# A change to a kernel

A Trainium2 kernel in raw Bass. Each change is traced through the code before it is run; then its result is given, and at the end why.

## The inputs

From the reference program:

~~~python
kernel_name = 'mk_xattn_ffn_d2_seqx_r8_b73f66'
~~~

The reference program's inputs, by name, type and shape:

~~~text
x: float32 [4, 512, 128]
ctx_1024: float32 [4, 154, 128]
mask_Bx1x1xS2_ik0: int32 [4, 1, 1, 154]
L0_xattn_ln1_w: float32 [128]
L0_xattn_ln1_b: float32 [128]
L0_xattn_ln2_w: float32 [128]
L0_xattn_ln2_b: float32 [128]
L0_xattn_Wq: float32 [128, 1024]
L0_xattn_Wkv: float32 [128, 2048]
L0_xattn_Wo: float32 [1024, 128]
L0_ffn_Wr: float32 [128, 8]
L0_ffn_br: float32 [8]
L0_ffn_Wd: float32 [8, 128, 16]
L0_ffn_bd: float32 [8, 16]
L0_ffn_Wu: float32 [8, 16, 128]
L0_ffn_bu: float32 [8, 128]
L1_xattn_Wq: float32 [128, 128]
L1_xattn_bq: float32 [128]
L1_xattn_Wk: float32 [128, 128]
L1_xattn_bk: float32 [128]
L1_xattn_Wv: float32 [128, 128]
L1_xattn_bv: float32 [128]
L1_xattn_Wo: float32 [128, 128]
L1_xattn_bo: float32 [128]
L1_ffn_router_w: float32 [128, 8]
L1_ffn_w1: float32 [8, 128, 352]
L1_ffn_v1: float32 [8, 128, 352]
L1_ffn_w2: float32 [8, 352, 128]
L1_ffn_bias: float32 [128]
~~~

## The kernel

This version passes the check below. Parts that the changes do not touch are left out, as marked.

~~~python
from contextlib import ExitStack
import numpy as np
import concourse.bass as bass
from concourse import mybir
F32 = mybir.dt.float32
F32R = mybir.dt.float32r
BF16 = mybir.dt.bfloat16
I32 = mybir.dt.int32
ALU = mybir.AluOpType
ACT = mybir.ActivationFunctionType
AX = mybir.AxisListType
P = 128
B, S, D = 4, 512, 128
C = 154
CT = C - P
TOK = B * S
NT = TOK // P
QT = S // P
H0, DH0 = 16, 64
PAIRS = H0 // 2
KV0 = C + S
NK = -(-KV0 // P)
KT = NK - 1
KTAIL = KV0 - KT * P
TAIL = KT * P
KC, KO, KH = 334, 332, 333
KW = TAIL + 32
KX = TAIL + 64
# ... lines 29 to 37 left out
UNITS0 = PAIRS * B
VP = 4
VN = VP * P
GROUPS = UNITS0 // VP
RING = 12
STEPS = UNITS0 * QT
# ... lines 44 to 60 left out
TAILS = G1 * CT
# ... lines 62 to 85 left out
def tail_constants():
    p = np.arange(P)
    own = (p[:, None] // CT == p[None, :] // 32) & (p[:, None] < TAILS)
    return own.astype(np.float32)
# ... lines 90 to 96 left out
def values_of(s):
    u, n = divmod(s, QT)
    g, i = divmod(u, VP)
# ... lines 100 to 106 left out
def rounds_of(s):
# ... lines 108 to 110 left out
    if u + 1 >= UNITS0:
# ... lines 112 to 121 left out
def side_of(s):
    u, n = divmod(s, QT)
    b, i = divmod(u, PAIRS)
# ... lines 125 to 143 left out
def build(nc, a, out):
    with ExitStack() as ctx:
        def sb(name, shape, dt=F32):
            return ctx.enter_context(nc.sbuf_tensor(name, shape, dt))
        def sem(name):
            return ctx.enter_context(nc.semaphore(name))
        ps = ctx.enter_context(nc.psum_tensor("ps", [P, 8, 512], F32))
        flat_ps = ps[:].rearrange("p b k -> p (b k)")
        consts = sb("consts", [P, C_ALL])
        ident = consts[:, C_IDENT:C_IDENT + P]
        expert_less_8 = consts[:, C_EXP:C_EXP + E]
        expert_of_row = consts[0:E, C_SEL:C_SEL + P]
        group_of_row = consts[:, C_GROUP:C_GROUP + G1]
        low_slots = consts[:, C_LOW:C_LOW + 2]
        fixed_rows = consts[:, C_FIXED:C_FIXED + 2]
        identb = sb("identb", [P, P], BF16)
        neg_place = sb("neg_place", [1, P], BF16)
        x = sb("x", [P, NT, D])
        xn = sb("xn", [P, NT, D])
        stats = sb("stats", [P, B * LN, 6])
        mv = sb("mv", [P, B * LN, 2])
        sd = sb("sd", [P, B * LN])
        rstd = sb("rstd", [P, B * LN])
        ctxT = sb("ctxT", [P, B, C])
        kvc = sb("kvc", [P, B, C])
        cols = sb("cols", [P, 5])
        rows = sb("rows", [P, 2, D])
        wd = sb("wd", [P, E, R])
        wu = sb("wu", [P, D])
        wr0 = sb("wr0", [P, E])
        wr1 = sb("wr1", [P, E])
        br = sb("br", [P, E])
# ... lines 176 to 190 stand in the diff
        nmax = sb("nmax", [P, 3, 2])
        den = sb("den", [P, 3, 2])
        rdn = sb("rdn", [P, 2, 2, QT])
        pT = sb("pT", [P, 2, 2 * KT + 2, S])
        big = sb("big", [P, RING, S])
        flat_prob = prob[:].rearrange("p s h k -> p (s h k)")
        turned_x, hidden = kvf[:, 0:S], kvc[:].rearrange("p b c -> p (b c)")[:, 0:S]
        wT = kvf[0:E, 0:S]
        adapter_routing = [kvf[:, S + i * QT * E:S + (i + 1) * QT * E].rearrange("p (t e) -> p t e", e=E) for i in range(6)]
        adapter_wgt = adapter_routing[5]
        red = sb("red", [P, NT])
        wsum = sb("wsum", [P, NT])
        adapter_red = red[:, 0:QT]
        flat_big = pT[:].rearrange("p s k q -> p (s k q)")
        used = {"n": 0}
        def carve(*shape):
            n = int(np.prod(shape))
            v = flat_big[:, used["n"]:used["n"] + n]
            used["n"] += n
            names = "abcd"[:len(shape)]
            if len(shape) == 1:
                return v
            return v.rearrange(f"p ({' '.join(names)}) -> p {' '.join(names)}", **dict(zip(names, shape)))
        used["n"] = (2 * KT + 2) * S
        ctx_in = carve(B, 2, D)
        ctxn = carve(B, 2, D)
        mask_r = carve(B, C).bitcast(I32)
        valid_r = carve(B, C)
        wraw = big[:].rearrange("p j q -> p (j q)")[:, (RING * S - PAIRS * 3 * P):].rearrange(
            "p (j k m) -> p j k m", j=PAIRS, k=3)
        used["n"] = 0
        vm = carve(2, GH, D)
        vt = carve(2, GH, D)
        q_full = carve(S)
        q_high = carve(S)
        k_full = carve(C)
        k_high = carve(C)
        k_slots = carve(C)
        cT = carve(P + TAILS)
        o_raw = carve(2, S)
# ... lines 231 to 236 stand in the diff
        second = sb("second", [P, 11 * D])
        flat_second = second[:]
        slots_2 = sb("slots_2", [P, GH, S + G1 * C], F32R)
        rest_of_v0 = sb("rest_of_v0", [P, 2 * NK * VN - 11 * D - GH * (S + G1 * C)])
        q_slots = slots_2[:, :, 0:S]
        k_diag = slots_2[:, :, S:S + G1 * C].rearrange("p h (g c) -> p h g c", g=G1)
        used["n"] = (2 * KT + 2) * S
        probm = carve(2, G1, S)
        probt = carve(2, S)
        wq1 = flat_second[:, 0:4 * D].rearrange("p (h m) -> p h m", h=GH)
        wk1 = flat_second[:, 4 * D:8 * D].rearrange("p (h m) -> p h m", h=GH)
        wv1 = flat_second[:, 8 * D:9 * D]
        bv1 = flat_second[:, 9 * D:10 * D]
        own_group = flat_second[:, 10 * D:11 * D]
        flat_w2 = flat_prob[:, 0:E * NF * D]
        w2_all = flat_w2.rearrange("p (e j d) -> p e j d", e=E, j=NF)
        flat_xn = xn[:].rearrange("p t d -> p (t d)")
        raw_experts = [flat_xn[:, 0:FF], flat_xn[:, FF:2 * FF]]
        flat_experts = rounded[:, 0:2 * E * FF]
# ... lines 256 to 262 stand in the diff
        xnT = flat_big0[:, 2 * TOK:3 * TOK]
        n_rows = CHOICES * HT * ROW
        rows_out = flat_big0[:, 0:n_rows].rearrange("p (k t c) -> p k t c", k=CHOICES, t=HT)
        row_in = flat_xn[:, 0:RB * ROW].rearrange("p (r c) -> p r c", r=RB)
        route_consts = flat_big0[:, n_rows:n_rows + R_ALL]
        assert n_rows + R_ALL <= 2 * TOK and RB * ROW <= NT * D
        earlier_rows = route_consts[:, R_EARLIER:R_EARLIER + P]
        all_rows = route_consts[:, R_ONES:R_ONES + P]
        steps_of_128 = route_consts[:, R_STEPS:R_STEPS + E]
        earlier_experts = route_consts[:, R_FIRST:R_FIRST + 2 * E * E].rearrange("p (a b) -> p a b", b=E)
        tile_no = route_consts[0:1, R_TILE:R_TILE + TILES]
        places = route_consts[:, R_PLACES:R_ALL].bitcast(I32).rearrange("p (k t) -> p k t", k=CHOICES)
        x_high = rounded[:, 2 * E * FF:2 * E * FF + 2 * P].rearrange("p (i s) -> p i s", i=2)
        x_low = rounded[:, 2 * E * FF + 2 * P:2 * E * FF + 4 * P].rearrange("p (i s) -> p i s", i=2)
        used["n"] = 0
        gg = carve(2, F)
        hid = carve(2, F)
        hidT = carve(2, NF * P)
        y_out = carve(YB, D)
        y_in = flat_big[:, (2 * KT + 2) * S:(2 * KT + 2) * S + 2 * CHOICES * S].rearrange(
            "p (i k t d) -> p i k t d", i=2, k=CHOICES, d=D)
        flat_kvc = kvc[:].rearrange("p b c -> p (b c)")
        route_n = [0]
        def small(*shape):
            n = int(np.prod(shape))
# ... lines 288 to 290 left out
            names = "abc"[:len(shape)]
            return v if len(shape) == 1 else v.rearrange(f"p ({' '.join(names)}) -> p {' '.join(names)}",
                                                         **dict(zip(names, shape)))
        hot = small(CHOICES, HT, E)
        lg, gate, g2, eq = (small(HT, E) for _ in range(4))
        slot_of, spread8 = small(HT, E), small(E, E)
        red8, n_tiles, slot_base = small(HT), small(E), small(E)
        first_last = small(2 * E)
        slots = small(CHOICES, HT).bitcast(I32)
        tile_expert = small(ALL_TILES).bitcast(I32)
        scans = [kvf[:, i * (HT + 4) * E:(i + 1) * (HT + 4) * E].rearrange("p (t e) -> p t e", e=E) for i in range(3)]
        n_scan = 3 * (HT + 4) * E
        scan_pads = kvf[:, 0:n_scan].rearrange("p (i t e) -> p i t e", i=3, e=E)[:, :, 0:4, :]
        wide = kvf[:, n_scan:n_scan + CHOICES * HT * E].rearrange("p (k t e) -> p k t e", k=CHOICES, t=HT)
        wider = kvf[0:1, n_scan:n_scan + TILES * E].rearrange("p (t e) -> p t e", e=E)
        earlier_tiles = kvf[:, n_scan + TILES * E:n_scan + TILES * E + 2 * E * E].rearrange("p (a b) -> p a b", b=E)
        assert n_scan + TILES * E + 2 * E * E <= KX
        sums = nc.dram_tensor("sums", (UNITS0, 2, S), F32).ap()
        x_rows = nc.dram_tensor("x_rows", (SLOTS, ROW), F32).ap()
        y_rows = nc.dram_tensor("y_rows", (CHOICES * TOK + SLOTS, D), F32).ap()
        valid_m = sb("valid_m", [P, 2, B])
        any_valid = sb("any_valid", [P, B])
        mcol = sb("mcol", [P, B, 4])
        neg_row = sb("neg_row", [1, B, C], BF16)
# ... lines 315 to 321 stand in the diff
            q1_proj q1_split q1_slots kv1_proj k1_split k1_slots k1_diag v1_zero v1_dve v1_pool
            max1 max1_taken rows1 q1_max s1 s1_taken pv1 o1_copied turned o_scaled backed oT_copied wo1 x3_done
            bo_added w_split xr_done xr_copied lg_done logit_ready gate_exp scan_done cn_done cn_taken
            rows_doubled slots_ready table_ready rows_spread bias_added
            x_turned x_hi x_lo g_done v_done gelu_done h_done h_turned hT_copied down_done y_done
            y_loaded0 y_loaded1 y_loaded2 y_loaded3 acc_done
            out_stored""".split() + [f"row_in{i}" for i in range(RB)] + [f"sent{i}" for i in range(YB)]
        s = {n: sem(n) for n in names}
        dve_n = [0]
        def link(eng, ins):
            dve_n[0] += 1
            ins.then_inc(s["dve_step"], 1)
            eng.wait_ge(s["dve_step"], dve_n[0])
        pr_no = {("q", 0, 0): 0, ("k", 0, 0): 1, ("k", 0, 1): 2}
        side_no, v_no, v_taken = {}, {}, {"v_act": 0, "v_dve": 0}
        for step in range(STEPS):
            for r, numbers, name in ((rounds_of(step), pr_no, "v_act"), (side_of(step), side_no, "v_dve")):
                if r is not None:
                    numbers[r] = len(numbers)
                    if r[0] == "v":
                        v_taken[name] += 1
                        v_no[r] = (name, v_taken[name])
        kb_order = []
        for u in range(-3, UNITS1):
# ... lines 346 to 357 left out
        def wait_taken(eng, kind, w, c):
            name, n = {"q": ("q_lo", w + 1), "k": ("k_lo", 2 * w + c + 1), "v": v_no.get((kind, w, c)),
                       "wo": ("wo_added", QT * w + c + 1), "xt": ("kvf_ready", w + 1), "xa": ("xa_done", w + 1),
# ... lines 361 to 365 left out
        T0, T1, PVB, PR = 4, 5, 6, 7
# ... lines 367 to 371 left out
        def _(sp):
# ... lines 373 to 379 left out
            for n, name in enumerate(["L0_xattn_ln1_w", "L0_xattn_ln1_b", "L0_xattn_ln2_w", "L0_xattn_ln2_b",
# ... lines 381 to 383 left out
            for n, name in enumerate(["L1_xattn_bo", "L1_ffn_bias"]):
# ... lines 385 to 401 left out
            sp.wait_ge(s["pool_step"], 1)
# ... lines 403 to 408 left out
            def spread_inverse(u):
# ... lines 410 to 413 left out
                if u > 1:
                    sp.wait_ge(s["o_done"], u - 1)
                for h in range(2):
                    sp.dma_start(pT[DH0 * h:DH0 * h + DH0, u % 2, 2 * KT + 1, :], sums[u, h, :].partition_broadcast(DH0)
                                 ).then_inc(s["inv_loaded"], 16)
            for u in range(UNITS0 - VP + 1):
                spread_inverse(u)
            sp.wait_ge(s["pv_done"], UNITS0 - VP)
# ... lines 422 to 430 left out
            for u in range(UNITS0 - VP + 1, UNITS0):
                spread_inverse(u)
            sp.wait_ge(s["pv_done"], UNITS0)
            w1, v1, w2 = a["L1_ffn_w1"], a["L1_ffn_v1"], a["L1_ffn_w2"]
            for j, (f0, fn) in enumerate(F_TILES):
# ... lines 436 to 439 left out
            for e in range(E):
                if e > 1:
                    sp.wait_ge(s["w_split"], 2 * (e - 1))
                for n, w in enumerate((w1, v1)):
# ... lines 444 to 478 left out
        def _(pe):
            mm = nc.tensor.matmul
            tr = nc.tensor.transpose
            def context_transposes(b, bank):
                for k, src in enumerate((ctxn, ctx_in)):
# ... lines 484 to 486 left out
            def values(g, kt, bank):
                b, pair = divmod(g * VP, PAIRS)
                pairs = slice(pair, pair + VP)
                if g > 1 and kt == 0:
                    pe.wait_ge(s["pv_done"], VP * (g - 1))
                if b == 0:
                    pe.wait_ge(s["ws_split"], 3 * (pair + VP))
                k = slice(kt * P, (kt + 1) * P) if kt < KT else slice(TAIL, KX)
                return three_pass(ps[0:k.stop - k.start, bank, :].rearrange("p (j m) -> p j m", j=VP),
                                  kvh[:, b % 2, k], kvl[:, b % 2, k], ws[:, pairs, 0, 2, :], ws[:, pairs, 1, 2, :])
            def three_pass(o, w_high, w_low, x_high, x_low):
                mm(o, w_high, x_high, start=True, stop=False)
                mm(o, w_high, x_low, start=False, stop=False)
                return mm(o, w_low, x_high, start=False, stop=True)
            def projection(kind, w, c):
                b, pair = divmod(w, PAIRS) if kind != "v" else (0, 0)
# ... lines 503 to 505 left out
                if pair == 0 and kind == "q":
                    pe.wait_ge(s["kv_split"], 2 * b + 2)
                if b == 0 and kind == "q":
                    pe.wait_ge(s["ws_split"], 3 * pair + 3)
                xh, xl = kvh[:, b % 2, :], kvl[:, b % 2, :]
                if kind == "q":
                    last = three_pass(ps[:, PR, :], ws[:, pair, 0, 0, :], ws[:, pair, 1, 0, :], xh[:, C:KV0], xl[:, C:KV0])
                elif kind == "k":
                    k = slice(0, KC) if c == 0 else slice(KC, KV0)
                    last = three_pass(ps[:, PR, 0:k.stop - k.start], ws[:, pair, 0, 1, :], ws[:, pair, 1, 1, :],
                                      xh[:, k], xl[:, k])
                else:
                    last = values(w, c, PR)
                last.then_inc(s["pr_done"], 1)
            def side(kind, w, c):
# ... lines 521 to 525 left out
                elif kind == "wo":
                    if c == 0:
                        pe.wait_ge(s["params_loaded"], 16 * N_PARAMS)
                    pe.wait_ge(s["o_done"], PAIRS * (w + 1))
                    for j in range(PAIRS):
                        last = mm(ps[:, T1, 0:P], big[:, (PAIRS * w + j) % RING, c * P:(c + 1) * P], wo0[:, j, :],
                                  start=(j == 0), stop=(j == PAIRS - 1))
# ... lines 533 to 538 left out
                last.then_inc(s["side_done"], 1)
            def adapter_round(kind, c):
                if kind in ("xa", "xb"):
                    pe.wait_ge(s["ln1_ready" if kind == "xa" else "ln2_ready"], c + 1)
                    for t in range(QT):
                        last = tr(ps[:, T1, t * P:(t + 1) * P], xn[:, QT * c + t, :], ident)
                elif kind == "lo":
                    pe.wait_ge(s["xa_done"], c + 1)
                    for t in range(QT):
                        last = mm(ps[:, T1, t * E:(t + 1) * E], turned_x[:, t * P:(t + 1) * P], wr0[:], start=True, stop=True)
                elif kind == "hd":
                    last = mm(ps[:, T1, :], wd[:].rearrange("p e r -> p (e r)"), turned_x, start=True, stop=True)
                elif kind == "wt":
                    pe.wait_ge(s["aw_done"], c + 1)
                    for t in range(QT):
                        last = tr(ps[0:E, T1, t * P:(t + 1) * P], adapter_wgt[:, t, :], ident)
                elif kind == "wb":
                    pe.wait_ge(s["wT_done"], c + 1)
                    last = mm(ps[:, T1, :], expert_of_row, wT, start=True, stop=True)
                else:
                    pe.wait_ge(s["hw_done"], c + 1)
                    for t in range(QT):
                        o = ps[:, T1, t * P:(t + 1) * P]
                        mm(o, hidden[:, t * P:(t + 1) * P], wu[:], start=True, stop=False)
                        last = mm(o, wT[:, t * P:(t + 1) * P], bu[:], start=False, stop=True)
                return last
            def scores(t):
                u, n = divmod(t, QT)
# ... lines 567 to 583 stand in the diff
                    pe.wait_ge(s["ev2"], t)
                if h == 1 and t > 0:
                    pe.wait_ge(s["ev1"], t)
                for k in range(QT):
                    last = tr(ps[:, T0 + h, k * P:(k + 1) * P], prob[:, t % 3, h, k * P:(k + 1) * P], ident)
                last.then_inc(s["t1_done" if h else "t0_done"], 1)
            def turn_rest(t):
                pe.wait_ge(s["ev0"], t + 1)
                pe.wait_ge(s["n_done"], 2 * t + 2)
                for h in range(2):
                    tr(ps[:, T0, h * P:(h + 1) * P], prob[:, t % 3, h, QT * P:TAIL], ident)
                tr(ps[0:DH0, T0, 2 * P:3 * P], prob_tail[:, t % 3, :], ident).then_inc(s["t2_done"], 1)
            def pv(u, part):
                if part == 0:
                    pe.wait_ge(s["ev0"], QT * u + QT)
                    pe.wait_ge(s["ev1"], QT * u + QT)
                    if u > 0:
                        pe.wait_ge(s["o_done"], u)
                if part == 2:
                    pe.wait_ge(s["ev2"], QT * u + QT)
                for k in ((0, 1), (2,), (3, 4), (5,))[part]:
                    if u % VP == 0:
                        wait_taken(pe, "v", u // VP, k)
                    for h in range(2):
                        i = QT * h + k if k < QT else (2 * QT + h if k == QT else 2 * KT)
                        last = mm(ps[DH0 * h:DH0 * h + DH0, PVB, :], v0[:, u // VP % 2, k, P * (u % VP) + DH0 * h:P * (u % VP) + DH0 * h + DH0],
                                  pT[:, u % 2, i, :], start=(k == 0), stop=(k == KT))
                if part == 3:
                    last.then_inc(s["pv_done"], 1)
            def q1_proj(y):
# ... lines 614 to 620 left out
                mm(ps[:, QB, :], wq1[:, y % GH, :], xnT[:, y // GH * S:(y // GH + 1) * S],
# ... lines 622 to 645 left out
            def kv1_proj(y):
                b, h = divmod(y, GH)
                kb_free("kv", y, 0)
                mm(ps[:, KB, 0:C], wk1[:, h, :], ctxT[:, b, :], start=True, stop=False)
                last = mm(ps[:, KB, 0:C], neg_place[:], neg_row[:, b, :], start=False, stop=True)
                if h == 0:
                    pe.wait_ge(s["ctx1_ready"], b + 1)
                    mm(ps[:, KB, 160:160 + D], cT[:, 0:P], wv1, start=True, stop=True)
                    last = mm(ps[0:TAILS, KB, 160 + D:160 + 2 * D], cT[:, P:P + TAILS], wv1, start=True, stop=True)
                last.then_inc(s["kv1_proj"], 1)
            def max1(z, t):
# ... lines 657 to 663 left out
                for c in range(2):
                    last = mm(ps[:, c, 0:2 * C], q_slots[:, z % GH, t * P:(t + 1) * P],
                              k_diag[:, z % GH, 2 * c:2 * c + 2, :], start=True, stop=True)
                last.then_inc(s["max1"], 1)
            def rows1(z):
# ... lines 669 to 671 left out
                for t in range(QT):
                    last = mm(ps[:, QB, t * P:(t + 1) * P], nmax1[:, t, :], identb[:], start=True, stop=True)
                last.then_inc(s["rows1"], 1)
            def scores1(u, j):
# ... lines 676 to 681 left out
                mm(ps[0:P if j < G1 else TAILS, 2 + n % 2, :], k, q_slots[:, h, :],
                   start=True, stop=True).then_inc(s["s1"], 1)
            def pv1(u):
# ... lines 685 to 687 left out
                if u == 2:
                    pe.wait_ge(s["o_done"], UNITS0)
# ... lines 690 to 695 left out
                for g in range(G1):
                    mm(ps[32 * g:32 * g + 32, OB[h // 2], :], vm[:, b % 2, h, 32 * g:32 * g + 32],
                       probm[:, u % 2, g, :], start=(h % 2 == 0), stop=False)
            def pv1_tail(u):
# ... lines 700 to 702 left out
                mm(ps[:, OB[h // 2], :], vt[0:TAILS, b % 2, h, :], probt[0:TAILS, u % 2, :],
                   start=False, stop=(h % 2 == 1)).then_inc(s["pv1"], 1)
            def extra(kind, b, half, bank):
# ... lines 706 to 715 left out
                else:
                    pe.wait_ge(s["oT_copied"], b + 1)
                    for t in range(QT):
                        last = mm(ps[:, bank, t * P:(t + 1) * P], oT[:, t * P:(t + 1) * P], wo1[:], start=True, stop=True)
                    last.then_inc(s["wo1"], 1)
            def route_round(kind, n, bank):
# ... lines 722 to 726 left out
                elif kind == "lg":
                    pe.wait_ge(s["xr_copied"], HALF_B * (n + 1))
                    for t in range(HT):
                        last = mm(ps[:, bank, t * E:(t + 1) * E], xnT[:, HTOK * n + t * P:HTOK * n + (t + 1) * P], wr1[:],
                                  start=True, stop=True)
                    last.then_inc(s["lg_done"], 1)
                else:
# ... lines 734 to 736 left out
                    mm(ps[:, bank, 0:E], earlier_rows, scans[2][:, HT + 3, :], start=True, stop=True)
                    mm(ps[:, bank, E:2 * E], all_rows, scans[2][:, HT + 3, :], start=True, stop=True).then_inc(s["cn_done"], 1)
# ... lines 739 to 749 left out
            def unit1(u):
# ... lines 751 to 755 left out
                if u == -2:
                    pe.wait_ge(s["o_done"], UNITS0)
                    for t in range(QT):
                        for j in range(PAIRS):
                            last = mm(ps[:, OB[0], t * P:(t + 1) * P], big[:, (UNITS0 - PAIRS + j) % RING, t * P:(t + 1) * P],
                                      wo0[:, j, :], start=(j == 0), stop=(j == PAIRS - 1))
                    last.then_inc(s["wo_last"], 1)
                if u in ADAPTER_EARLY:
                    kb_free(ADAPTER_EARLY[u], B - 1, 0)
                    adapter_round(ADAPTER_EARLY[u], B - 1).then_inc(s["side_done"], 1)
# ... lines 766 to 792 left out
                if u in ADAPTER_LATE:
                    kb_free(ADAPTER_LATE[u], B - 1, 0)
                    adapter_round(ADAPTER_LATE[u], B - 1).then_inc(s["side_done"], 1)
# ... lines 796 to 854 left out
            def up(i):
# ... lines 856 to 862 left out
                for n, (bank, read, done) in enumerate(((GB[i % 2], "gelu_done", "g_done"), (VB[i % 2], "h_done", "v_done"))):
# ... lines 864 to 868 left out
                    mm(o, x_high[:, i % 2, :], high, start=True, stop=False)
                    mm(o, x_high[:, i % 2, :], low, start=False, stop=False)
                    mm(o, x_low[:, i % 2, :], high, start=False, stop=True).then_inc(s[done], 1)
            def turn_hidden(i):
# ... lines 873 to 875 left out
                for j, (f0, fn) in enumerate(F_TILES):
                    last = tr(ps[0:fn, HB, j * P:(j + 1) * P], hid[:, i % 2, f0:f0 + fn], ident)
                last.then_inc(s["h_turned"], 1)
            def down(i):
# ... lines 880 to 883 left out
                for j, (f0, fn) in enumerate(F_TILES):
                    last = mm(ps[:, YBANK, 0:D], hidT[0:fn, i % 2, j * P:(j + 1) * P], flat_w2[0:fn, bass.ds(first + j * D, D)],
# ... lines 886 to 898 left out
                    up(i)
                if i + 1 < ALL_TILES:
                    expert_number(i + 1)
                if i + 2 < ALL_TILES:
                    turn_rows(i + 2)
                if 1 <= i <= ALL_TILES:
                    turn_hidden(i - 1)
                if i in late_rounds:
                    kb_taken(*{1: ("wo", B - 1, 0), 2: ("xr", 2, 0), 3: ("xr", 3, 0), 5: ("lg", 1, 0)}[i])
                    route_round(*late_rounds[i], RBANK)
                if i >= 2:
                    down(i - 2)
        @block.scalar
        def _(act):
            cp = nc.scalar.copy
            af = nc.scalar.activation
            for n, name in enumerate(["L0_xattn_Wq", "L0_xattn_Wkv", "L0_xattn_Wkv"]):
                src = a[name][:, H0 * DH0 * (n // 2):H0 * DH0 * (n // 2 + 1)].rearrange("d (j m) -> d j m", j=PAIRS)
                act.dma_start(wraw[:, :, n, :], src).then_inc(s["w_loaded"], 16)
            root_n = [0]
            def roots(first=0, past=NT):
                root_n[0] += 1
                act.wait_ge(s["var_ready"], root_n[0])
                af(sd[:, first:past], mv[:, first:past, 1], ACT.Sqrt).then_inc(s["sd_ready"], 1)
# ... lines 923 to 932 stand in the diff
                act.wait_ge(s["m_done"], 2 * t + h + 1)
                if t > 2 and h == 0:
                    act.wait_ge(s["t2_done"], t - 2)
                af(prob[:, t % 3, h, :].rearrange("p (c k) -> p c k", c=2), scores_view(h), ACT.Exp,
                   bias=nmax[:, t % 3, h:h + 1], accum_out=den[:, t % 3, h:h + 1]).then_inc(s["e_done"], 1)
            def keep_four(t):
                u, n = divmod(t, QT)
                act.wait_ge(s["t0_done"], t + 1)
                if n == 0 and u > 1:
                    act.wait_ge(s["pv_done"], u - 1)
                cp(pT[:, u % 2, 0:QT, n * P:(n + 1) * P],
                   ps[:, T0, :].rearrange("p (k q) -> p k q", k=QT)).then_inc(s["ev0"], 1)
            def keep_rest(t):
                u, n = divmod(t, QT)
                act.wait_ge(s["t2_done"], t + 1)
                cp(pT[:, u % 2, 2 * QT:2 * KT + 1, n * P:(n + 1) * P],
                   ps[:, T0, 0:3 * P].rearrange("p (k q) -> p k q", k=3)).then_inc(s["ev2"], 1)
            def adapter_gates(c):
                act.wait_ge(s["lg_shifted"], c + 1)
                af(adapter_routing[1], adapter_routing[0], ACT.Exp).then_inc(s["lg_exp"], 1)
            def adapter_gelu(c):
                act.wait_ge(s["hd_done"], c + 1)
                af(hidden, hidden, ACT.Gelu_apprx_tanh).then_inc(s["h_gelu"], 1)
            roots(0, LN)
# ... lines 957 to 979 left out
            def copy_turned(c, bank):
                act.wait_ge(s["xr_done"], c + 1)
                cp(xnT[:, c * S:(c + 1) * S], ps[:, bank, :]).then_inc(s["xr_copied"], 1)
            def q1_split(y):
                act.wait_ge(s["q1_proj"], y + 1)
                if y == 0:
                    act.wait_ge(s["pv_done"], UNITS0 - 1)
# ... lines 987 to 1007 left out
            def copy_result(b, half):
# ... lines 1009 to 1011 left out
                cp(o_raw[:, half, :], ps[:, OB[half], :]).then_inc(s["o1_copied"], 1)
            def copy_oT(b, bank):
# ... lines 1014 to 1016 left out
                cp(oT, ps[:, bank, :]).then_inc(s["oT_copied"], 1)
# ... lines 1018 to 1057 left out
            def split_rows(i):
# ... lines 1059 to 1061 left out
                cp(x_high[:, i % 2, :], ps[:, XB, 0:P]).then_inc(s["x_hi"], 1)
# ... lines 1063 to 1067 left out
            def copy_hidden(i):
# ... lines 1069 to 1071 left out
                cp(hidT[:, i % 2, 0:2 * P], ps[:, HB, 0:2 * P])
                fn = F_TILES[-1][1]
                cp(hidT[0:fn, i % 2, 2 * P:3 * P], ps[0:fn, HB, 2 * P:3 * P]).then_inc(s["hT_copied"], 1)
# ... lines 1075 to 1091 left out
        def _(dve):
# ... lines 1093 to 1106 left out
            def apply(t, src, dst):
                p = src.shape[0]
                return ts(dst, src, mv[0:p, t, 0:1], rstd[0:p, t:t + 1], ALU.subtract, ALU.mult)
# ... lines 1110 to 1123 left out
            v.memset(v0[DH0:P, :, KT, :], 0.0)
            link(dve, v.memset(mv[:], 0.0))
            v.memset(v_own[0:32, 0:DH0], 1.0)
            link(dve, v.memset(v_own[32:DH0, DH0:P], 1.0))
            def masks():
                dve.wait_ge(s["mask_loaded"], 16 * 6)
                tc(valid_m[:, 0, :], mask_i[:])
                tc(valid_m[:, 1, :], mask_t[:])
                link(dve, tc(valid_r, mask_r))
                ts(valid_m[:], valid_m[:], 0.0, None, ALU.not_equal)
                link(dve, ts(valid_r, valid_r, 0.0, None, ALU.not_equal))
                link(dve, rd(any_valid[:], valid_r, AX.X, ALU.max))
                for k in range(2):
                    ts(mcol[:, :, 2 * k], valid_m[:, k, :], 1.0 / DH1 ** 0.5, None, ALU.mult)
                    ts(mcol[:, :, 2 * k + 1], valid_m[:, k, :], -NEG, NEG, ALU.mult, ALU.add)
                link(dve, ts(valid_r[0:1], valid_r[0:1], -NEG, NEG, ALU.mult, ALU.add))
                for k in range(2):
                    tt(mcol[:, :, 2 * k + 1], mcol[:, :, 2 * k + 1], any_valid[:], ALU.mult)
                link(dve, tc(neg_row[:], valid_r[0:1]))
            def latents_out(b, bank):
                if b > 0:
                    dve.wait_ge(s["kv_split"], 2 * b)
                return ts(kvf[:, 0:S], ps[:, bank, :], cols[:, 2:3], cols[:, 3:4], ALU.mult, ALU.add)
            def context_out(b, bank):
                ts(kvc[:, b, :], ps[:, bank, 0:C], cols[:, 0:1], cols[:, 1:2], ALU.mult, ALU.add)
                tc(ctxT[:, b, :], ps[:, bank, 160:160 + C]).then_inc(s["ct_taken"], 1)
            def low(kind, w, c):
                if kind == "v":
                    return
# ... lines 1153 to 1163 stand in the diff
                    tc(v0[:, w % 2, c, :], ps[:, T1, :]).then_inc(s["v_dve"], 1)
                elif kind == "v":
                    tt(v0[0:DH0, w % 2, KT, :].rearrange("p (j m) -> p j m", j=VP),
                       ps[0:DH0, T1, :].rearrange("p (j m) -> p j m", j=VP),
                       v_own[:].unsqueeze(1).broadcast_to([DH0, VP, P]), ALU.mult).then_inc(s["v_dve"], 1)
                elif kind == "wo":
                    tt(x[:, QT * w + c, :], x[:, QT * w + c, :], ps[:, T1, 0:P], ALU.add).then_inc(s["wo_added"], 1)
                elif kind == "xt":
                    latents_out(w, T1).then_inc(s["kvf_ready"], 1)
                else:
                    adapter_out(kind, w)
            def adapter_out(kind, c):
                if kind == "xa":
                    dve.wait_ge(s["kv_split"], 2 * B)
                    tc(turned_x, ps[:, T1, :]).then_inc(s["xa_done"], 1)
                elif kind == "lo":
                    lg, red = adapter_routing[0], adapter_red
                    tt(lg, ps[:, T1, 0:QT * E].rearrange("p (t e) -> p t e", e=E),
                       br[:].unsqueeze(1).broadcast_to([P, QT, E]), ALU.add).then_inc(s["lo_done"], 1)
                    dve.wait_ge(s["lo_done"], c + 1)
                    link(dve, rd(red, lg, AX.X, ALU.max))
                    tt(lg, lg, red.unsqueeze(2).broadcast_to([P, QT, E]), ALU.subtract).then_inc(s["lg_shifted"], 1)
                elif kind == "hd":
                    ts(hidden, ps[:, T1, :], cols[:, 4:5], None, ALU.add).then_inc(s["hd_done"], 1)
# ... lines 1188 to 1198 left out
                else:
                    tc(xnT[:, c * S:(c + 1) * S], ps[:, T1, :]).then_inc(s["xnT_done"], 1)
# ... lines 1201 to 1244 left out
            def adapters_between(t):
                if t in (75, 76, 107):
                    c = {75: 0, 76: 1, 107: 2}[t]
                    dve.wait_ge(s["wo_added"], QT * (c + 1))
# ... lines 1249 to 1253 left out
                for c, first in enumerate((83, 95, 112)):
# ... lines 1255 to 1264 left out
            def take_max(t, h):
                dve.wait_ge(s["s_done"], 2 * t + h + 1)
# ... lines 1267 to 1273 left out
            def keep_other_four(t):
                u, n = divmod(t, QT)
                dve.wait_ge(s["t1_done"], t + 1)
                if n == 0 and u > 1:
                    dve.wait_ge(s["pv_done"], u - 1)
                tc(pT[:, u % 2, QT:2 * QT, n * P:(n + 1) * P],
                   ps[:, T1, :].rearrange("p (k q) -> p k q", k=QT)).then_inc(s["ev1"], 1)
            def head_out(u):
                dve.wait_ge(s["pv_done"], u + 1)
                dve.wait_ge(s["inv_loaded"], 32 * (u + 1))
                tt(big[:, u % RING, :].rearrange("r (n p) -> r n p", p=P), ps[:, PVB, :].rearrange("r (n p) -> r n p", p=P),
                   pT[:, u % 2, 2 * KT + 1, :].rearrange("r (p n) -> r n p", p=P), ALU.mult).then_inc(s["o_done"], 1)
# ... lines 1286 to 1295 left out
            def v1_spread(b):
# ... lines 1297 to 1299 left out
                for rows_of, o, n in ((slice(0, P), vm, 160), (slice(0, TAILS), vt, 160 + D)):
# ... lines 1301 to 1305 left out
            def take_max1(z, t):
                dve.wait_ge(s["max1"], QT * z + t + 1)
                rd(nmax1[:, t, :].rearrange("p (g x) -> p g x", g=G1)[:, :, 0:1].rearrange("p (c g) x -> p c (g x)", c=2),
# ... lines 1309 to 1329 left out
            def route_logits(n, bank):
# ... lines 1331 to 1333 left out
                tt(lg, raw, red8.unsqueeze(2).broadcast_to([P, HT, E]), ALU.subtract).then_inc(s["logit_ready"], 1)
# ... lines 1335 to 1470 left out
            for t in range(STEPS + QT + 1):
# ... lines 1472 to 1482 left out
                if t % (QT * PAIRS) == 2 * QT and t + QT * PAIRS < STEPS:
                    first_apply(sources(t // (QT * PAIRS) + 1)[0:QT])
# ... lines 1485 to 1507 left out
            def split_rows_low(i):
# ... lines 1509 to 1511 left out
                tt(x_low[:, i % 2, :], ps[:, XB, 0:P], x_high[:, i % 2, :].bitcast(F32), ALU.subtract).then_inc(s["x_lo"], 1)
# ... lines 1513 to 1540 left out
                    weigh(i - 2)
                if i == 0:
                    inverse(HT, NT)
                    dve.wait_ge(s["rows_spread"], 16 * CHOICES * HT)
                    ln_apply(2, "ln3_ready")
                    ln_apply(3, "ln3_ready")
                if i == 3:
                    route_logits(1, RBANK)
                    route_choice(0)
                if i == 4:
                    route_choice(1)
                    route_scan(1)
                if i == 5:
                    route_gates(1)
                    route_bases(1, RBANK)
                    route_slots(1)
                if i == 6:
                    route_table(1)
                if i in (TILES + 10, TILES + 12):
                    combine((i - TILES - 10) // 2)
            for c in range(HALF_B, B):
                combine(c)
        @block.gpsimd
        def _(pool):
            g = nc.gpsimd
# ... lines 1566 to 1573 stand in the diff
                g.tensor_scalar(raw[:, 0, :], raw[:, 0, :], 1.0 / DH0 ** 0.5, None, ALU.mult).then_inc(s["ws_split"], 1)
                pool.wait_ge(s["ws_split"], 3 * pair + 1)
                g.tensor_copy(ws[:, pair, 0, :, :], raw).then_inc(s["ws_split"], 1)
                pool.wait_ge(s["ws_split"], 3 * pair + 2)
                g.tensor_tensor(ws[:, pair, 1, :, :], raw, ws[:, pair, 0, :, :].bitcast(F32),
                                ALU.subtract).then_inc(s["ws_split"], 1)
            def split_kv(b):
                pool.wait_ge(s["kvf_ready"], b + 1)
                pool.wait_ge(s["ct_taken"], b + 1)
                parts = ((slice(0, C), kvc[:, b, :]), (slice(C, KV0), kvf[:, 0:S]),
                         (slice(KW, KW + KTAIL), kvf[:, S - KTAIL:S]))
                for cols_of, src in parts:
                    ins = g.tensor_copy(kvh[:, b % 2, cols_of], src)
                ins.then_inc(s["kv_split"], 1)
                pool.wait_ge(s["kv_split"], 2 * b + 1)
                for cols_of, src in parts:
                    ins = g.tensor_tensor(kvl[:, b % 2, cols_of], src, kvh[:, b % 2, cols_of].bitcast(F32), ALU.subtract)
                ins.then_inc(s["kv_split"], 1)
            def tails_and_sums(t):
                if t > 2:
                    pool.wait_ge(s["t2_done"], t - 2)
                for h in range(2):
# ... lines 1596 to 1609 stand in the diff
                    split_kv(u // PAIRS + 1)
            def context1(b):
                if b > 0:
                    pool.wait_ge(s["kv1_proj"], GH * (b - 1) + 1)
                g.tensor_copy(cT[:, 0:P], ctxT[:, b, 0:P])
                g.tensor_copy(cT[:, P:P + TAILS].rearrange("p (g c) -> p g c", g=G1),
                              ctxT[:, b, P:C].unsqueeze(1).broadcast_to([P, G1, CT])).then_inc(s["ctx1_ready"], 1)
            def spread(y):
                b, h = divmod(y, GH)
                pool.wait_ge(s["k1_slots"], y + 1)
                if y >= GH:
                    pool.wait_ge(s["s1"], (G1 + 1) * (y - GH + 1))
                g.tensor_tensor(k_diag[:, h, :, :], k_slots.unsqueeze(1).broadcast_to([P, G1, C]),
                                group_of_row.unsqueeze(2).broadcast_to([P, G1, C]), ALU.mult).then_inc(s["k1_diag"], 1)
                g.tensor_tensor(k_tails[:, h, :].rearrange("p (g c) -> p g c", g=G1),
                                k_slots[:, P:C].unsqueeze(1).broadcast_to([P, G1, CT]),
                                group_of_row.unsqueeze(2).broadcast_to([P, G1, CT]), ALU.mult).then_inc(s["k1_diag"], 1)
                if h == 0:
                    pool.wait_ge(s["v1_dve"], 2 * b + 2)
# ... lines 1629 to 1635 stand in the diff
            for o in (vm, vt):
                for e in range(2):
                    for n in range(2):
                        ins = g.memset(o[:, n, :, :].rearrange("p (k e) (g c) -> p e k g c", e=2, g=G1)
                                       [:, e, :, :, 2 * DH1 + e], 1.0)
            ins.then_inc(s["v1_zero"], 1)
            pool.wait_ge(s["second_loaded"], 16 * LOADS1)
            context1(0)
            for y in range(GH):
                spread(y)
                if y == 1:
                    context1(1)
            def add_bo(c):
                pool.wait_ge(s["ln2_ready"], c + 1)
                g.tensor_tensor(x[:, QT * c:QT * (c + 1), :], x[:, QT * c:QT * (c + 1), :],
                                rows[:, 0:1, :].broadcast_to([P, QT, D]), ALU.add).then_inc(s["bo_added"], 1)
            def split_expert(e):
                raw = raw_experts[e % 2]
                pool.wait_ge(s[f"raw{e % 2}"], 32 * (e // 2 + 1))
                g.tensor_copy(experts[:, e, 0, :], raw).then_inc(s["w_split"], 1)
                pool.wait_ge(s["w_split"], 2 * e + 1)
                g.tensor_tensor(experts[:, e, 1, :], raw, experts[:, e, 0, :].bitcast(F32), ALU.subtract).then_inc(s["w_split"], 1)
            for c in range(B - 1):
                add_bo(c)
# ... lines 1660 to 1711 left out
def kernel(**inputs):
# ... lines 1713 to 1726 left out
    out = nc.dram_tensor("out_0_dram", (B, S, D), F32, kind="ExternalOutput").ap()
# ... lines 1728 to 1730 left out
~~~

## The check

Each version is built for the chip and then run in the instruction-level simulator with its race detector on. The run must end, and the outputs must be finite and agree with the reference within bounds. A version can fail by a data race, a semaphore race, a deadlock, NaN or inf, wrong values, a read of memory that it has not written, or a refusal by the build. The simulator fills memory that was never written with NaN and refuses most reads of bytes that still belong to an earlier tile.

## Change 1, to the kernel above

~~~diff
--- before.py
+++ after.py
@@ -176,15 +176,17 @@
         bu = sb("bu", [E, D])
         wo1 = sb("wo1", [P, D])
         wo0 = sb("wo0", [P, PAIRS, D])
-        n_ws, n_kv, n_qk = PAIRS * 2 * 3 * P, 2 * KX, 4 * (S + KV0 + 2)
-        rounded = sb("rounded", [P, n_ws + 2 * n_kv + n_qk], F32R)
+        n_ws, n_kv, n_q, n_k = PAIRS * 2 * 3 * P, 2 * KX, 4 * S, 4 * (KV0 + 2)
+        rounded = sb("rounded", [P, n_ws + 2 * n_kv + n_q + n_k + 2 * S], F32R)
         ws = rounded[:, 0:n_ws].rearrange("p (j h k m) -> p j h k m", j=PAIRS, h=2, k=3)
         kvh = rounded[:, n_ws:n_ws + n_kv].rearrange("p (s k) -> p s k", s=2)
         kvl = rounded[:, n_ws + n_kv:n_ws + 2 * n_kv].rearrange("p (s k) -> p s k", s=2)
-        qk = rounded[:, n_ws + 2 * n_kv:].rearrange("p (h s k) -> p h s k", h=2, s=2)
+        n_q, n_k = n_ws + 2 * n_kv + n_q, n_ws + 2 * n_kv + n_q + n_k
+        q_twice = rounded[:, n_ws + 2 * n_kv:n_q].rearrange("p (s h k) -> p s h k", s=2, h=2)
+        k_both = rounded[:, n_q:n_k].rearrange("p (s h k) -> p s h k", s=2, h=2)
+        ql = rounded[:, n_k:].rearrange("p (s k) -> p s k", s=2)
+        own = [slice(0, DH0), slice(DH0, P)]
         kvf = sb("kvf", [P, KX])
-        qh, ql = qk[:, 0, :, 0:S], qk[:, 1, :, 0:S]
-        kh, kl = qk[:, 0, :, S:S + KV0], qk[:, 1, :, S:S + KV0]
         v_own = sb("v_own", [DH0, P])
         prob = sb("prob", [P, 3, 2, KV0])
         prob_tail = sb("prob_tail", [P, 3, DH0])
@@ -231,6 +233,7 @@
         o_tok = carve(QT, D)
         oT = carve(S)
         rec = carve(2, QT * G1, 2)
+        nmax1 = carve(QT * P // 2).bitcast(BF16).rearrange("p (t m) -> p t m", t=QT)
         assert used["n"] <= (2 * KT + 2) * S
         with nc.sbuf_tensor("v0", [P, 2, NK, VN], F32) as v0:
             pass
@@ -256,7 +259,6 @@
         experts = flat_experts.rearrange("p (e c n) -> p e c n", e=E, c=2)
         k_tails = sb("k_tails", [P, GH, TAILS], F32R)
         b_slots = sb("b_slots", [P, 2, GH])
-        nmax1 = sb("nmax1", [P, QT, P], BF16)
         mask_i = sb("mask_i", [P, B], I32)
         mask_t = sb("mask_t", [P, B], I32)
         flat_big0 = big[:].rearrange("p j q -> p (j q)")
@@ -315,7 +317,7 @@
         names = """x_first x_rest ctx_loaded first_params params_loaded mask_loaded w_loaded
             raw0 raw1 w2_loaded slots_cleared route_loaded dve_step pool_step var_ready sd_ready lat_ready
             ct_done ct_taken xt0_done kvf_ready kv_split ws_split
-            pr_done side_done wo_added q_lo k_lo hi_done v_act v_dve
+            pr_done side_done wo_added q_lo k_lo hi_done q_copied v_act v_dve
             s_done m_done e_done r_done inv_stored inv_loaded n_done t0_done t1_done t2_done ev0 ev1 ev2 pv_done o_done
             wo_last x1_done ln1_ready xa_done lo_done lg_shifted lg_exp hd_done h_gelu aw_done wT_done hw_done x2_done
             ln2_ready ln3_ready xnT_done second_loaded b_slots_done ctx1_ready
@@ -567,17 +569,20 @@
                 if n == 0:
                     pe.wait_ge(s["q_lo"], u + 1)
                     pe.wait_ge(s["k_lo"], 2 * u + 2)
+                    pe.wait_ge(s["q_copied"], 32 * (u + 1))
                 q = slice(n * P, (n + 1) * P)
-                for i, (qs, ks) in enumerate(((qh, kh), (ql, kh), (qh, kl))):
+                for i in range(2):
                     for c in range(2):
                         for h in range(2):
                             if t > 0 and i == 0 and c == 0:
                                 pe.wait_ge(s["e_done"], 2 * t - 1 + h)
-                            r = slice(DH0 * h, DH0 * h + DH0)
-                            last = mm(ps[:, 2 * h + c, 0:KC], qs[r, u % 2, q], ks[r, u % 2, c * KO:c * KO + KC],
-                                      start=(i == 0), stop=(i == 2))
-                            if i == 2 and c == 1:
-                                last.then_inc(s["s_done"], 1)
+                            k, o = slice(c * KO, c * KO + KC), ps[:, 2 * h + c, 0:KC]
+                            if i == 0:
+                                mm(o, q_twice[:, u % 2, h, q], k_both[:, u % 2, h, k], start=True, stop=False)
+                            else:
+                                last = mm(o, ql[own[h], u % 2, q], k_both[own[h], u % 2, h, k], start=False, stop=True)
+                                if c == 1:
+                                    last.then_inc(s["s_done"], 1)
             def turn_four(t, h):
                 pe.wait_ge(s["e_done"], 2 * t + h + 1)
                 if h == 0 and t > 0:
@@ -923,10 +928,14 @@
             def high(kind, w, c):
                 act.wait_ge(s["pr_done"], pr_no[kind, w, c] + 1)
                 if kind == "q":
-                    cp(qh[:, w % 2, :], ps[:, PR, :]).then_inc(s["hi_done"], 1)
+                    for r, h in zip(own, range(2)):
+                        last = cp(q_twice[r, w % 2, h, :], ps[r, PR, :])
+                    last.then_inc(s["hi_done"], 1)
                 elif kind == "k":
                     k = slice(0, KC) if c == 0 else slice(KC, KV0)
-                    cp(kh[:, w % 2, k], ps[:, PR, 0:k.stop - k.start]).then_inc(s["hi_done"], 1)
+                    for r, h in zip(own, range(2)):
+                        last = cp(k_both[r, w % 2, h, k], ps[r, PR, 0:k.stop - k.start])
+                    last.then_inc(s["hi_done"], 1)
                 else:
                     cp(v0[:, w % 2, c, :], ps[:, PR, :]).then_inc(s["v_act"], 1)
             def exps(t, h):
@@ -1153,11 +1162,15 @@
                 i = 3 * w + {"q": 1, "k": 2 + c}[kind]
                 dve.wait_ge(s["hi_done"], i)
                 if kind == "q":
-                    tt(ql[:, w % 2, :], ps[:, PR, :], qh[:, w % 2, :].bitcast(F32), ALU.subtract).then_inc(s["q_lo"], 1)
+                    for r, h in zip(own, range(2)):
+                        last = tt(ql[r, w % 2, :], ps[r, PR, :], q_twice[r, w % 2, h, :].bitcast(F32), ALU.subtract)
+                    last.then_inc(s["q_lo"], 1)
                 else:
                     k = slice(0, KC) if c == 0 else slice(KC, KV0)
-                    tt(kl[:, w % 2, k], ps[:, PR, 0:k.stop - k.start], kh[:, w % 2, k].bitcast(F32),
-                       ALU.subtract).then_inc(s["k_lo"], 1)
+                    for r, h in zip(own, range(2)):
+                        last = tt(k_both[own[1 - h], w % 2, h, k], ps[r, PR, 0:k.stop - k.start],
+                                  k_both[r, w % 2, h, k].bitcast(F32), ALU.subtract)
+                    last.then_inc(s["k_lo"], 1)
             def side_out(kind, w, c):
                 dve.wait_ge(s["side_done"], side_no[kind, w, c] + 1)
                 if kind == "v" and c < KT:
@@ -1566,8 +1579,7 @@
             g.memset(mask_t[:], 0).then_inc(s["pool_step"], 1)
             for t in (kvh, kvl):
                 g.memset(t[:, :, KV0:KX].bitcast(F32), 0.0)
-            g.memset(prob_tail[:], 0.0)
-            g.memset(nmax1[:], 0.0).then_inc(s["pool_step"], 1)
+            g.memset(prob_tail[:], 0.0).then_inc(s["pool_step"], 1)
             pool.wait_ge(s["pool_step"], 2)
             def split_weights(pair):
                 raw = wraw[:, pair, :, :]
@@ -1596,14 +1608,22 @@
                     pool.wait_ge(s["e_done"], 2 * t + h + 1)
                     g.tensor_copy(prob_tail[:, t % 3, 32 * h:32 * h + KTAIL],
                                   prob[:, t % 3, h, TAIL:KV0]).then_inc(s["n_done"], 1)
+            def copy_queries(w):
+                pool.wait_ge(s["hi_done"], 3 * w + 1)
+                for h in range(2):
+                    g.dma_start(q_twice[own[1 - h], w % 2, h, :], q_twice[own[h], w % 2, h, :]).then_inc(s["q_copied"], 16)
             pool.wait_ge(s["w_loaded"], 48)
             split_weights(0)
             split_kv(0)
-            for pair in range(1, VP):
+            split_weights(1)
+            copy_queries(0)
+            for pair in range(2, VP):
                 split_weights(pair)
             for t in range(STEPS):
                 u, n = divmod(t, QT)
                 tails_and_sums(t)
+                if n == 1 and u + 1 < UNITS0:
+                    copy_queries(u + 1)
                 if t < PAIRS - VP:
                     split_weights(VP + t)
                 if n == 2 and u % PAIRS == 3 and u + PAIRS < UNITS0:
@@ -1629,7 +1649,8 @@
                     g.tensor_tensor(vt[0:TAILS, b % 2, :, :], vt[0:TAILS, b % 2, :, :],
                                     own_group[0:TAILS, :].unsqueeze(1).broadcast_to([TAILS, GH, D]),
                                     ALU.mult).then_inc(s["v1_pool"], 1)
-            pool.wait_ge(s["pv_done"], UNITS0 - 1)
+            pool.wait_ge(s["o_done"], UNITS0 - 1)
+            g.memset(nmax1, 0.0)
             for o in (vm, vt):
                 g.memset(o, 0.0).then_inc(s["pool_step"], 1)
             pool.wait_ge(s["pool_step"], 4)
~~~

### Trace

1. The diff, hunk by hunk.
- `rounded`: the `qk` part (4·(512+668) = 4720 words) becomes `q_twice` (2048), `k_both` (2672) and `ql` (1024). `own` names the two partition halves.
- `nmax1` is carved from `pT` after `rec`; the separate tensor is removed.
- A new semaphore, `q_copied`.
- `scores`: one 128-row matmul and one 64-row matmul per (c, h) replace three 64-row ones. It gains a wait on `q_copied`.
- ACT `high` writes `q_twice` and `k_both`, one half at a time.
- DVE `low` writes `ql` and the opposite half of `k_both`.
- Pool drops the early `nmax1` memset, adds `copy_queries` (DMAs), the first one right after `split_weights(1)`, waits on `o_done` instead of `pv_done`, and memsets `nmax1` there.

2. Layout. The right side of `n_q, n_k = n_ws + 2 * n_kv + n_q, ...` is evaluated with the old values. KX = 704, so n_ws + 2·n_kv = 6144 + 2816 = 8960. `q_twice` is 8960..11008, `k_both` 11008..13680, `ql` 13680..14704, exactly the allocated size. Scores for c=1 read 332..666 of a 668-word row, all of it written by chunks 0:334 and 334:666.

3. Space. `rounded` grows by 4096 B and `nmax1` gives back 1024 B, a net +3072 B per partition. The visible large tensors are `pT` 49152, `rounded` 58816, `big` 24576, `v0` 24576, `prob` 15984, `x` and `xn` 16384, with roughly 21 KB in smaller ones. That gives about 211,000 B against about 208 KiB. Several sizes (`C_ALL`, `R`, `LN`) are in left-out lines, so an exact total cannot be formed. This stays a residual risk.

4. Are the three products still the same? For head h, `q_twice[own[h],·,h]` is q high and the DMA puts the same values in `own[1-h]`. `k_both[own[h],·,h]` is k high; DVE puts k low in `own[1-h]`. The 128-row matmul gives qh·kh + qh·kl. The second matmul adds `ql[own[h]]` · `k_both[own[h],·,h]` = ql·kh. All three terms are present. Start is set only at i=0 and stop only at i=1. Each of banks 0..3 holds one group, so no start clears another group's bits.

5. Banks and counts in `scores`. Before the first write to bank 2h the code waits `e_done` 2t−1+h, and bank 2h+1 comes later in PE order. `s_done` increments at i=1, c=1, for h=0 and then h=1, in the old order. The Trainium skill states that matmuls complete in program order, so the increment covers the c=0 matmul also. The 64-row tiles for h=0 and h=1 use different banks, and the 128-row matmuls share rows with both.

6. Operand legality. In `low` for k, both inputs are on partitions `r` and the output is on the other half. Start partitions are 0 or 64, with 64 partitions. No second PSUM input exists, and there is only one SBUF tensor input. The DMA moves F32R to F32R; the DMA page treats a float32r destination as a cast that only GpSimd may issue, and `g.dma_start` is GpSimd. Rounded values cast again do not change. Each of the 64 rows is a 2048-byte contiguous run.

7. Does `low` race with itself? The h=0 call reads `k_both[0:64,·,0]` and writes `k_both[64:128,·,0]`. The h=1 call reads and writes plane 1. There is no read-after-write between them. Each of the two-op sequences signals on its second op, on strict FIFO engines.

8. `q_copied`, first trips. Pool runs `copy_queries(0)`: wait `hi_done` ≥ 1, then two DMAs, total 32. PE at t=0 waits 32. Can DMAs of unit 1 fill that count early? `copy_queries(1)` is issued at t=1 after `tails_and_sums(1)`, which waits `e_done` ≥ 4. That exp needs scores(1), behind PE's wait for 32. In the middle, for u=10: PE waits 352, and `copy_queries(11)` follows `e_done` ≥ 84, again behind that wait. Last: `copy_queries(31)` at t=121, total 1024, waited at u=31. Only full counts can meet each wait.

9. Does a DMA overwrite plane w%2 while scores of w−2 read it? The DMA follows `hi_done` 3w+1, which follows `pr_done` of q w. It also follows `e_done` of the second step of unit w−1, and PE had then completed all scores of w−2 in order. The later ACT write of w+2 follows scores of w, which waited for the DMA. Both directions close.

10. Can Pool's new waits deadlock? At the start, q 0 has number 0 in `pr_no` and needs `ws_split` 3 and `kv_split` 2, both given before `copy_queries(0)`. Group 0's values need `ws_split` 12, which now lies behind the copy. PE's prologue order is left out; with q 0 as the first projection round, no cycle shows. For w=1, q needs `ws_split` 6, and `split_weights(1)` precedes the copy. At n=1 Pool waits for the next unit's q, the first of that unit's rounds by `3 * w + {"q": 1, ...}`; `rounds_of` is mostly left out. Nothing printed makes that projection wait for later Pool work.

11. `nmax1` carve. Sizes: 1024+1024+512+512+3·154+232+1024+512+512+64 = 5878; plus 256 = 6134 ≤ 6144, so the assert holds, with GH = 4 and G1 = 4 as the code implies. The words lie in `pT[:, 0, 11, :]` (5632..6143), the inverse that `head_out` reads for even u. The last such u is 30. The new `pool.wait_ge(s["o_done"], UNITS0 - 1)` waits for 31, so `head_out(30)` has read it, and the inverse DMA for 30 landed before that. Unit 31 uses slot 1.

12. Is `nmax1` zeroed before use? The memset precedes those of `vm` and `vt`, and Pool waits `pool_step` 4 (1+1+2) before `spread`. DVE writes `nmax1` only after `max1`, a score against `k_diag`, which Pool writes after that. `rows1` then reads zeros in the unused columns. The dropped memset leaves `prob_tail` holding the second `pool_step` increment, so 2 is still reached.

13. Can the stronger wait block? `head_out(30)` needs `pv_done` 31 and `inv_loaded` 992, from SP, whose middle lines are partly left out. No printed line there waits on Pool's late memsets. ACT's first `q1_split` still waits `pv_done` 31 and writes `q_full` at 2048..2560, clear of the inverse.

14. Experts overlay `rounded`. Their raw loads follow `pv_done` 32, after every score and every query DMA, so the new layout adds no hazard there.

15. Weighing. The riskiest new access is the partition-crossing query DMA, closed by `pe.wait_ge(s["q_copied"], 32 * (u + 1))` together with the `e_done` wait ahead of each new copy. The moved `nmax1` is closed by the `o_done` wait. What remains is SBUF space and the unseen prologue order. The forecast is that the version passes.

Verdict before the run: it passes the check (chance of passing: 83 in 100).

### Result

The version passed the check. It also gave the right result on a Trainium2 chip.

## Why change 1 passed

A near version failed with a data race:

~~~text
RaceCondition: Single-core race (core 0)
WRITE(pT) without proper synchronization with prior op WRITE(pT) that updates inv_loaded to 976, but this WRITE only waited on inv_loaded >= 960. The prior op is SDMA packets on HWDGE queue of SP (qSPDynamicHW) engines 0,1,2,3,4,5,6,7,8,9,10,11,12,13,14,15 (#161 on engine 0).
Prior Instruction I-306 :  SP DMACopy wait:S[o_done]>=29 out=[dt.float32@pT_set+5632:[[12288, 64], [1, 512]]] in=[dt.float32@sums_set+30720:[[0, 64], [1, 512]]] queue=qSPDynamicHW mode=Copy oob_is_err=True cce_op=AluOpType.bypass single_packet=False ant_dge_precooked=False  update:S[inv_loaded]+=16
[cut]
~~~

From that version to this one:

~~~diff
--- before.py
+++ after.py
@@ -1650,5 +1650,5 @@
                                     own_group[0:TAILS, :].unsqueeze(1).broadcast_to([TAILS, GH, D]),
                                     ALU.mult).then_inc(s["v1_pool"], 1)
-            pool.wait_ge(s["pv_done"], UNITS0 - 1)
+            pool.wait_ge(s["o_done"], UNITS0 - 1)
             g.memset(nmax1, 0.0)
             for o in (vm, vt):
~~~

The place most easily broken is the new home of `nmax1`. By the code's carve sizes it covers words 5878 to 6133 of `pT`. The inverse row of each even unit is `pT[..., u % 2, 2 * KT + 1, :]`, words 5632 to 6143, so the two overlap. The last even unit is 30.

The line that keeps it right is `pool.wait_ge(s["o_done"], UNITS0 - 1)`. `o_done` at 31 means `head_out(30)` has finished, and that waited on `inv_loaded` at 32·31 = 992. Both DMAs of unit 30 have then landed and been read before `g.memset(nmax1, 0.0)`.

The near version waited on `pv_done` at 31 instead. The last part of `pv(30)` follows only `o_done` at 30, hence `inv_loaded` at 960. The message shows exactly this: the write "only waited on inv_loaded >= 960", while I-306, writing `pT_set+5632` from `sums_set+30720` (30·1024, so unit 30, h = 0), raises it to 976. The message cuts off before the later write; it is likely the `nmax1` memset, because the `vm` and `vt` memsets stay below word 2048 and only this wait differs.

The deciding rule comes from the code and the message: a reused region that SP's DMAs fill needs a wait that covers the last DMA into it. The DMA page agrees that only the full count shows the data landed.

The trace in hindsight. The forecast was right. Step 11 decided it: it placed `nmax1` inside the inverse row (5878 + 256 = 6134, against 5632 to 6143), named unit 30 as the last user, and closed the overlap with `o_done` at 31. The near run confirms this closure. 

Step 3's total rested on unprinted sizes, and the build settles that it fits. Step 10 rested on the left-out prologue and most of `rounds_of`; step 13 on partly left-out SP lines. The pass shows no deadlock from either. Step 9's claim about the write for w+2 also leans on the left-out round order; the race detector reported nothing there, and the chip gave the right result.

To carry over. When a scratch tensor moves into a region that DMAs fill for each unit, check that the wait before its first write covers the last DMA into those bytes and its reader. A count from another consumer of the same unit, here `pv_done`, need not cover it.
